# A change to a kernel

A Trainium2 kernel in raw Bass. Each change is traced through the code before it is run; then its result is given, and at the end why.

## The inputs

From the reference program:

~~~python
kernel_name = 'mk_perceiver_d1_seqx_r4_9c2898'
~~~

The reference program's inputs, by name, type and shape:

~~~text
x: float32 [16, 64, 1024]
ctx_4096: float32 [16, 1024, 1024]
L0_xattn_x1_scale: float32 [1]
L0_xattn_x1_zp: float32 [1]
L0_xattn_x2_scale: float32 [1]
L0_xattn_x2_zp: float32 [1]
L0_attn_Wqkv: float32 [1024, 1088]
L0_attn_Wo: float32 [1024, 1024]
L0_ffn_weight: float32 [1024, 1024]
L0_ffn_bias: float32 [1024]
L0_ffn_gate_w: float32 [8, 1024]
L0_ffn_in_channel_scale: float32 [8, 1024]
L0_ffn_out_channel_scale: float32 [8, 1024]
~~~

## The kernel

This version passes the check below. Parts that the changes do not touch are left out, as marked.

~~~python
from contextlib import ExitStack
import numpy as np
import concourse.bass as bass
from concourse import mybir
F32 = mybir.dt.float32
F16 = mybir.dt.float16
BF16 = mybir.dt.bfloat16
FP8 = mybir.dt.float8e4
I16 = mybir.dt.int16
I32 = mybir.dt.int32
ALU = mybir.AluOpType
ACT = mybir.ActivationFunctionType
AX = mybir.AxisListType
P = 128
B, S, H = 16, 64, 1024
TILES = B * S // P
NH, D = 32, 32
NQKV = NH * D + 2 * D
KT = H // P
E = 8
HALF = 512
EPS = 1e-5
# ... lines 23 to 28 stand in the diff
def alibi_table():
    base = 2.0 ** (-2.0 ** (-(np.log2(NH) - 3)))
    slopes = (base ** np.arange(1, NH + 1, dtype=np.float64)).astype(np.float32)
    pos = np.arange(S, dtype=np.float32)
# ... lines 33 to 36 left out
class Step:
    T_ORDER = [("M", "PT00"), ("M", "PT01"), ("M", "PT10"), ("M", "PT11"), ("M", "Ta0"), ("M", "Ta1"),
               ("F", "T10"), ("F", "T11"), ("M", "T20"), ("M", "T21"), ("F", "Tk"), ("M", "rl"),
               ("F", "Tq0"), ("N", "T0"), ("F", "Tq1"), ("M", "rT"), ("M", "is0"), ("M", "is1")]
    def __init__(self, i, j, offset, used):
        self.i, self.j, self.offset, self.used = i, j, offset, used
        fixed = isinstance(i, int)
        self.next = not fixed or i + 1 < TILES
        self.front = not fixed or 0 <= i < TILES
        self.middle = not fixed or 1 <= i <= TILES
        self.back = not fixed or i >= 2
        has = {"N": self.next, "F": self.front, "M": self.middle}
        self.names = [n for r, n in self.T_ORDER if has[r]]
    def parity(self, ahead=0):
# ... lines 51 to 58 stand in the diff
        return (self.used[0] + self.names.index(name)) // 2 + self.used[1]
    def last_bank(self, back):
# ... lines 61 to 63 left out
def plain_step(i):
    n = 0
    for k in range(-1, i):
        has = {"N": k + 1 < TILES, "F": 0 <= k < TILES, "M": 1 <= k <= TILES}
        n += sum(has[r] for r, _ in Step.T_ORDER)
    return Step(i, 0, i, (n, 0))
def loop_step(j, offset):
    first, per = plain_step(1).used[0], len(Step.T_ORDER) // 2
    return Step(j * 2 + offset, j, offset, (first, (j * 2 + (offset - 1)) * per))
class Chain:
    def __init__(self, e, sem, per_round):
        self.e, self.sem, self.per_round = e, sem, per_round
        self.n, self.rounds = 0, 0
    def link(self, ins):
        ins.then_inc(self.sem, 1)
        self.n += 1
# ... lines 80 to 96 stand in the diff
        chain.n, chain.rounds = start + rounds * chain.per_round, 0
    for i in range(TILES - 1, TILES + 2):
        second_half(plain_step(i))
        if i < TILES + 1:
# ... lines 101 to 104 left out
def build(nc, x, context, s1_in, z1_in, s2_in, z2_in, wqkv, wo, w_t, bias, gate_t, in_scale,
          out_scale, alibi, part_mask, out):
    ctx = ExitStack()
    with ctx:
        def sb(name, shape, dt):
            return ctx.enter_context(nc.sbuf_tensor(name, shape, dt))
        def sem(name):
            return ctx.enter_context(nc.semaphore(name))
# ... lines 113 to 115 left out
        alibi_sb = sb("alibi_sb", [P, NH // 2 * S], F32)
        bias_sb = sb("bias_sb", [P, H], F32)
        gate_sb = sb("gate_sb", [P, KT, E], F32)
        insc = sb("insc", [4 * E, H], F16)
        outsc = sb("outsc", [4 * E, H], F16)
# ... lines 121 to 123 left out
        mask_sb = sb("mask_sb", [4 * E, 2], F32)
# ... lines 125 to 128 left out
        (qS1, qZ1, qS2, qZ2) = (quant[:, k:k + 1] for k in range(4))
        qpar = sb("qpar", [P, 10], F32)
        (qR1, qR2, qZi, qF, qZ2s, qS12, qC, qKf, qT1, qT2) = (qpar[:, k:k + 1] for k in range(10))
# ... lines 132 to 135 left out
        X = [sb(f"X{k}", [P, H], F32) for k in range(2)]
        X2 = sb("X2", [P, H], F32)
# ... lines 138 to 142 left out
        ln2T = sb("ln2T", [P, KT, P], F32)
        attT = [sb(f"attT_{p}", [P, KT, P], F16) for p in ("hi", "lo")]
# ... lines 145 to 148 left out
        Pr = sb("Pr", [P, 2, NH // 2 * S], F32)
        PT = [sb(f"PT_{p}", [P, 2, HALF], F16) for p in ("hi", "lo")]
        tok = sb("tok", [P, H], F32)
# ... lines 152 to 158 left out
        rs = sb("rs", [P, 4], F32)
        rstack = sb("rstack", [P, 4, E], F16)
        rT = sb("rT", [4 * E, P], F16)
        C = ctx.enter_context(nc.psum_tensor("C", [P, 2, HALF], F32))
        T = ctx.enter_context(nc.psum_tensor("T", [P, 2, HALF], F32))
# ... lines 164 to 169 stand in the diff
        s_out = sem("s_out")
        s_init = sem("s_init")
        s_prep = sem("s_prep")
        s_prepa = sem("s_prepa")
# ... lines 174 to 201 left out
        s_an = sem("s_an")
        s_Ta = sem("s_Ta")
        s_tahi = sem("s_tahi")
# ... lines 205 to 222 left out
        s_free = [sem(f"s_free{k}") for k in range(2)]
# ... lines 224 to 232 left out
        pieces = {0: [("qkv", k) for k in range(KT)],
                  1: [("wo", k) for k in range(KT // 2)] + [("ffn", k) for k in range(KT // 2)]}
        def uses(t, c):
            more = 0 if isinstance(t, int) and t == 0 else 2 if isinstance(t, int) and t == 1 else 4
            return t * 2 + (c // RING + more)
        def subtract_max(e, s, h, b):
            rows = Pr[:, b, h * HALF:(h + 1) * HALF].rearrange("p (g k) -> p g k", k=S)
# ... lines 240 to 245 stand in the diff
            def load_piece(slot, use, dst, src):
                at_least(e, s_rf[slot], use)
                e.dma_start(dst, src).then_inc(s_ld[slot], 16)
            e.dma_start(quant[:, 0:1], s1_in.rearrange("(o c) -> o c", o=1).broadcast_to([P, 1]))\
# ... lines 250 to 252 left out
            e.dma_start(quant[:, 2:3], s2_in.rearrange("(o c) -> o c", o=1).broadcast_to([P, 1]))\
                .then_inc(s_quant, 16)
            e.dma_start(quant[:, 3:4], z2_in.rearrange("(o c) -> o c", o=1).broadcast_to([P, 1]))\
                .then_inc(s_quant, 16)
# ... lines 257 to 276 stand in the diff
                            dst, src = ring[:, slot, 0:NQKV], wqkv_v[:, k, :]
                        else:
# ... lines 279 to 291 stand in the diff
                                     fill=1.0, base=0, pattern=[[-1, P]], channel_multiplier=1))
            for m in (*kbd, *vbd):
                link(e.memset(m[:, :, :], 0.0))
# ... lines 295 to 299 left out
            def inv_std(k, t, factor):
# ... lines 301 to 303 left out
                e.tensor_tensor(rstd[k][:, 2:3], rstd[k][:, 1:2], consts[:, factor:factor + 1],
                                ALU.mult).then_inc(s_rstd[k], 1)
            def first_half(s):
                if s.middle:
                    subtract_max(e, s, 0, 1)
                    subtract_max(e, s, 1, 1)
                for n in range(2):
                    if s.back:
                        cols = slice(n * HALF, (n + 1) * HALF)
                        e.wait_ge(s_fe, (s.i - 2) * 2 + n + 1)
                        if n == 0:
                            e.wait_ge(s_x2b, s.i - 1)
                        e.tensor_tensor(X2[:, cols], X2[:, cols], XL[:, cols], ALU.add).then_inc(s_y, 1)
            def second_half(s):
                if s.front:
# ... lines 319 to 329 stand in the diff
                    e.wait_ge(s_row, s.i + 2)
                    nx = X[s.parity(1)]
                    e.tensor_tensor(nx[:, :], nx[:, :], rowsum[:, 1:2].broadcast_to([P, H]), ALU.add)\
                        .then_inc(s_xc, 1)
            run_steps(e, first_half, second_half, chain)
        @block.scalar
        def _(e):
            def hi_part(dst, src, scale, done):
                e.activation(dst, src, ACT.Identity, scale=scale).then_inc(done, 1)
            def load_x(s):
                at_least(e, s_x2, s.i * 2)
                e.dma_start(X[s.parity(1)][:, :], x_v[bass.ds(s.i + 1, 1)].rearrange("o p h -> (o p) h"))\
                    .then_inc(s_x[s.parity(1)], 16)
            def conv(t, c):
                slot, use = c % RING, uses(t, c)
                e.wait_ge(s_ld[slot], (use + 1) * 16)
# ... lines 346 to 355 stand in the diff
                        dst, src, f, sc = Wqkv[0][:, k, :], ring[:, slot, 0:NQKV], ACT.Identity, C_W
                    else:
                        src = ring[:, slot, :].rearrange("p (k n) -> p k n", k=2)
                        dst = (Wo[0] if kind == "wo" else sgn)[:, 2 * k:2 * k + 2, :]
                        f, sc = (ACT.Identity, C_W) if kind == "wo" else (ACT.Sign, 1.0)
                    if kind == "ffn":
                        e.activation(dst, src, f, scale=sc, saturate=False).then_inc(s_rf[slot], 1)
                    else:
                        e.activation(dst, src, f, scale=sc).then_inc(s_whi, 1)
            def exp(s, h, b):
# ... lines 366 to 368 left out
                e.activation(Pr[:, b, cols], Pr[:, b, cols], ACT.Exp).then_inc(s_exp, 1)
# ... lines 370 to 378 left out
            def store(s):
                t = s.i - 2
                e.wait_ge(s_y, t * 2 + 2)
                e.dma_start(out_v[bass.ds(t, 1)].rearrange("o p h -> (o p) h"), X2[:, :])\
                    .then_inc(s_out, 16)
            def pt_hi(s, h, b):
                n = (s.i - 1) * 4 + 2 * h + b
# ... lines 386 to 397 stand in the diff
                if c == 0:
                    at_least(e, s_ffn, (s.i - 1) * 2)
                hi_part(T16[0][:, 4 * c:4 * c + 4, :].rearrange("p k t -> p (k t)"),
                        T[:, s.bank(f"T1{c}"), :], 1.0, s_t1hi)
# ... lines 402 to 406 left out
            def kv_copy(s):
                e.wait_ge(s_qkv, s.i * 3 + 1)
                at_least(e, s_Tq, s.i * 3)
                e.activation(q_sb[:, H:].rearrange("p (r d) -> p r d", r=4),
                             C[:, 0, 0:D].unsqueeze(1).broadcast_to([P, 4, D]), ACT.Identity,
                             scale=dq).then_inc(s_q, 1)
                at_least(e, s_pv, s.i * 4)
                for b in range(2):
                    for h in range(2):
                        last = e.activation(vbd[0][h * S:(h + 1) * S, b, h * D:(h + 1) * D],
                                            C[b * S:(b + 1) * S, 0, D:2 * D], ACT.Identity, scale=dq)
                last.then_inc(s_vhi, 1)
# ... lines 419 to 437 left out
            def t0_copy(s):
# ... lines 439 to 441 left out
                e.activation(aT[:, :, :].rearrange("p k t -> p (k t)"), T[:, bank, :].bitcast(BF16),
                             ACT.Identity).then_inc(s_free[bank], 1)
            def router_exp(s):
                m = s.i - 1
                e.wait_ge(s_nmx, m + 1)
                e.activation(rt[:, E:2 * E], rt[:, 0:E], ACT.Exp, bias=rs[:, 0:1]).then_inc(s_rexp, 1)
# ... lines 448 to 453 left out
            def xs_hi(s, c):
                m = s.i - 1
                e.wait_ge(s_xs, m * 2 + c + 1)
                if c == 0 and s.front:
                    e.wait_ge(s_qkv, s.i * 3 + 3)
# ... lines 459 to 469 stand in the diff
                    conv(s.i, 6)
                if b:
# ... lines 472 to 479 left out
                if f:
                    conv(s.i, 7)
# ... lines 482 to 516 stand in the diff
                    t2_copy(s, 0)
# ... lines 518 to 524 stand in the diff
                if f:
# ... lines 526 to 538 stand in the diff
            chain = Chain(e, s_dve, 2 * LINKS)
            link = chain.link
            def lo_part(dst, src, hi, scale, done):
                if scale == 1.0:
                    e.tensor_tensor(dst, src, hi, ALU.subtract).then_inc(done, 1)
                else:
# ... lines 545 to 558 stand in the diff
            link(e.tensor_tensor(qT1, qF, zfrac[:, 0, 0:1], ALU.subtract))
# ... lines 560 to 580 stand in the diff
                        hi, lo, src = Wqkv[0][:, k, :], Wqkv[1][:, k, :], ring[:, slot, 0:NQKV]
                    else:
                        hi, lo = (w[:, 2 * k:2 * k + 2, :] for w in Wo)
                        src = ring[:, slot, :].rearrange("p (k n) -> p k n", k=2)
                    lo_part(lo, src, hi, C_W, s_rf[slot])
            def stats(k, src, waits):
# ... lines 587 to 591 left out
            def norm(k, t, src, ins_done):
                e.wait_ge(s_rstd[k], t + 1)
# ... lines 594 to 600 stand in the diff
                else:
# ... lines 602 to 607 stand in the diff
                                accum_out=rowsum[:, 0:1]).then_inc(s_a, 1)
                e.wait_ge(s_a, t + 1)
                e.tensor_scalar(rowsum[:, 1:2], rowsum[:, 0:1], qKf, qC, ALU.add, ALU.mult)\
                    .then_inc(s_row, 1)
            def stats0(s):
                e.wait_ge(s_x[s.parity(1)], (s.pair(1) + 1) * 16)
                stats(0, X[s.parity(1)], lambda h: None)
            def clip(t, c):
                slot = c % RING
                e.wait_ge(s_rf[slot], uses(t, c) + 1)
                at_least(e, s_ctx, t * 4 + c // 2 - 1)
                e.tensor_scalar(b16[:, slot, :, :].rearrange("p k n -> p (k n)"), i16[:, c % 2, :],
                                -128.0, 127.0, ALU.max, ALU.min).then_inc(s_clip, 1)
            def x1(s):
                src = X[s.parity()]
                e.wait_ge(s_ctx, s.i * 4 + 4)
                e.wait_ge(s_xc, s.i + 1)
                e.scalar_tensor_tensor(src[:, :], C[:, :, :].rearrange("p a n -> p (a n)"), qS12,
                                       src[:, :], ALU.mult, ALU.add).then_inc(s_x1, 1)
# ... lines 627 to 638 left out
            def v_lo(s):
                e.wait_ge(s_vhi, s.i + 1)
                for b in range(2):
                    for h in range(2):
                        at = (slice(h * S, (h + 1) * S), b, slice(h * D, (h + 1) * D))
                        last = e.scalar_tensor_tensor(vbd[1][at], C[b * S:(b + 1) * S, 0, D:2 * D],
                                                      1.0 / (C_W * C_LN), vbd[0][at],
                                                      ALU.mult, ALU.subtract)
                last.then_inc(s_v, 1)
            def q_lo(s, c):
                e.wait_ge(s_qhi, s.i * 3 + (c + 1) % 3 + 1)
                if c < 2:
                    bank = s.bank(f"Tq{c}")
                    hi, lo = (t[:, :, 4 * c:4 * c + 4, :].rearrange("p b g t -> p g b t") for t in qT)
                    lo_part(lo, T[:, bank, :].rearrange("p (g b t) -> p g b t", b=2, t=S), hi, 1.0,
                            s_free[bank])
                else:
                    bank = s.bank("Tk")
                    for j in range(4):
                        at = (slice(32 * j, 32 * j + 32), slice(None), slice(S * j, S * j + S))
                        last = e.tensor_tensor(kbd[1][at], T[32 * j:32 * j + 32, bank, 0:P]
                                               .rearrange("p (b k) -> p b k", b=2), kbd[0][at],
                                               ALU.subtract)
# ... lines 662 to 667 stand in the diff
                                       ALU.mult, ALU.add).then_inc(s_stt, 1)
            def row_max(s, h, b):
                e.wait_ge(s_stt, (s.i - 1) * 4 + 2 * h + b + 1)
                e.tensor_reduce(mx[:, b, 8 * h:8 * h + 8], Pr[:, b, h * HALF:(h + 1) * HALF]
                                .rearrange("p (g k) -> p g k", k=S), AX.X, ALU.max).then_inc(s_mx, 1)
            def pt_lo(s, h, b):
                bank = s.bank(f"PT{h}{b}")
                e.wait_ge(s_pthi, (s.i - 1) * 4 + 2 * h + b + 1)
                lo_part(PT[1][:, b, :], T[:, bank, :], PT[0][:, b, :], 1.0, s_free[bank])
            def attn_rows(s, h, b):
                n = (s.i - 1) * 4 + 2 * h + b
                e.wait_ge(s_pv, n + 1)
                at_least(e, s_an, n)
                u = R[:, 2 * b + h, 0:4 * UNITS].rearrange("p (u w) -> p u w", w=UNITS)
                link(e.reciprocal(rcp[:, :, :], u[:, :, 2 * D:UNITS]))
                o = tok[:, (2 * b + h) * 256:(2 * b + h + 1) * 256]
                e.tensor_tensor(o.rearrange("p (u h d) -> p u h d", u=4, h=2),
# ... lines 685 to 696 stand in the diff
                e.wait_ge(s_wo, m * 2 + n + 1)
                at_least(e, s_out, m * 16)
                cols = slice(n * HALF, (n + 1) * HALF)
                e.scalar_tensor_tensor(X2[:, cols], R[:, n, :], 1.0 / (C_W * C_ATT), src[:, cols],
                                       ALU.mult, ALU.add).then_inc(s_x2, 1)
            def stats2(s):
                stats(2, X2, lambda h: e.wait_ge(s_x2, (s.i - 1) * 2 + h + 1))
            def norm2(s):
# ... lines 705 to 709 left out
                norm(2, m, X2, lambda ins: ins.then_inc(s_xl2, 1))
            def router_max(s):
                m, bank = s.i - 1, s.bank("rl")
                e.wait_ge(s_rl, m + 1)
                e.tensor_copy(rt[:, 0:E], T[:, bank, 0:E]).then_inc(s_free[bank], 1)
                e.wait_ge(s_free[bank], s.turn("rl") + 1)
                e.tensor_reduce(rs[:, 0:1], rt[:, 0:E], AX.X, ALU.max, negate=True).then_inc(s_nmx, 1)
# ... lines 717 to 737 left out
            def result(s, n):
# ... lines 739 to 742 left out
                e.scalar_tensor_tensor(XL[:, cols], R[:, 2 + n, :], 1.0 / C_XS, XL[:, cols],
                                       ALU.mult, ALU.mult).then_inc(s_fe, 1)
            def first_half(s):
                f, m, b = s.front, s.middle, s.back
                if m:
                    row_max(s, 0, 0)
                    subtract_max(e, s, 0, 0)
# ... lines 750 to 848 stand in the diff
                return bank
            def emptied(s, name):
                e.wait_ge(s_free[s.bank(name)], s.turn(name) + 1)
# ... lines 852 to 855 left out
            def t0(s):
# ... lines 857 to 859 left out
                for k in range(KT):
                    last = e.transpose(T[:, bank, :].bitcast(BF16)[:, k * P:(k + 1) * P],
                                       rows[:, k, :], ident_b[:, :])
                last.then_inc(s_T0, 1)
            def context(t, pair, s=None):
# ... lines 865 to 869 left out
                def products(k, lhs, first, last):
                    for n in range(2):
                        for b in range(2):
                            ins = e.matmul(C[b * S:(b + 1) * S, n, :], lhs(b),
# ... lines 874 to 884 left out
            def transposes(s, name, blocks, done):
                bank = bank_for(s, name)
                for n, src in enumerate(blocks):
                    last = e.transpose(T[:, bank, n * P:(n + 1) * P], src, ident[:, :])
                last.then_inc(done, 1)
            def t1(s):
                e.wait_ge(s_xl1, s.i + 1)
                for c in range(2):
# ... lines 893 to 913 stand in the diff
                if c < 2:
# ... lines 915 to 918 left out
            def scores(s, h, b):
# ... lines 920 to 925 left out
                for half in range(2):
                    pair = 2 * h + half
                    lhs = [t[:, b, 2 * pair:2 * pair + 2, :].rearrange("p g t -> p (g t)") for t in qT]
                    last = split_product(R[:, 2 * b + h, half * 256:(half + 1) * 256],
                                         lhs, [k[:, b, :] for k in kbd], True, True)
                last.then_inc(s_sc, 1)
# ... lines 932 to 939 left out
            def pv(s, h, b):
# ... lines 941 to 950 left out
                for n in range(4):
                    dst = R[:, 2 * b + h, n * UNITS:(n + 1) * UNITS]
# ... lines 953 to 970 stand in the diff
                if k == KT - 1:
                    last.then_inc(s_wo, 1)
# ... lines 973 to 978 left out
            def router(s):
# ... lines 980 to 982 left out
                for k in range(KT):
                    last = e.matmul(T[:, bank, 0:E], ln2T[:, k, :], gate_sb[:, k, :],
                                    start=k == 0, stop=k == KT - 1)
                last.then_inc(s_rl, 1)
# ... lines 987 to 992 left out
            def inscale(s, c):
                bank = bank_for(s, f"is{c}")
# ... lines 995 to 1001 stand in the diff
                                    start=True, stop=True)
                last.then_inc(s_is, 1)
            def outscale(s, n):
                bank = s.last_bank(1 - n)
                e.wait_ge(s_free[bank], s.turns_before(bank))
                if s.middle:
                    e.wait_ge(s_stt, (s.i - 1) * 4 + 2 + n)
                elif n == 0:
                    e.wait_ge(s_x2, TILES * 2)
                ins = e.matmul(R[:, n, :], rT[:, :], outsc[:, n * HALF:(n + 1) * HALF],
                               start=True, stop=True)
                if n == 1:
                    ins.then_inc(s_os, 1)
            def ffn(s, n, ks):
                for k in ks:
                    for part in range(2):
                        last = e.matmul(R[:, 2 + n, :], T16[part][:, k, :],
                                        sgn[:, k, n * HALF:(n + 1) * HALF],
# ... lines 1020 to 1026 stand in the diff
                    outscale(s, 0)
                    ffn(s, 0, low)
# ... lines 1029 to 1038 left out
                    pt(s, 1, 0)
                    pt(s, 1, 1)
# ... lines 1041 to 1080 stand in the diff
                if f:
                    tq(s, 1)
# ... lines 1083 to 1107 left out
    high = (np.arange(4 * E) // E % 2 == 0).astype(np.float32)
# ... lines 1109 to 1117 left out
~~~

## The check

Each version is built for the chip and then run in the instruction-level simulator with its race detector on. The run must end, and the outputs must be finite and agree with the reference within bounds. A version can fail by a data race, a semaphore race, a deadlock, NaN or inf, wrong values, a read of memory that it has not written, or a refusal by the build. The simulator fills memory that was never written with NaN and refuses most reads of bytes that still belong to an earlier tile.

## Change 1, to the kernel above

~~~diff
--- before.py
+++ after.py
@@ -23,6 +23,7 @@
 NEG_INF = -1e30
 SCALE = float(D) ** -0.5
 C_W, C_LN, C_ATT, C_XS = 256.0, 1024.0, 16.0, 16.0
+FILL = 4
 ITEMS = 8
 RING = 4
 UNITS = 66
@@ -51,8 +52,8 @@
         return (self.offset + ahead) % 2
     def pair(self, ahead=0):
         return self.j + (self.offset + ahead) // 2
-    def is_step(self, i):
-        return isinstance(self.i, int) and self.i == i
+    def is_step(self, *steps):
+        return isinstance(self.i, int) and self.i in steps
     def bank(self, name):
         return (self.used[0] + self.names.index(name)) % 2
     def turn(self, name):
@@ -80,17 +81,17 @@
         self.e.wait_ge(self.sem, self.rounds + self.n)
 def run_steps(e, first_half, second_half, chain=None):
     second_half(plain_step(-1))
-    first_half(plain_step(0))
-    second_half(plain_step(0))
-    first_half(plain_step(1))
-    rounds = (TILES - 2) // 2
+    for i in range(FILL):
+        first_half(plain_step(i))
+        second_half(plain_step(i)) if i < FILL - 1 else None
+    rounds = (TILES - FILL) // 2
     start = chain.n if chain else 0
     with e.Fori(0, rounds) as j:
         if chain:
             chain.rounds = j * chain.per_round
         for u in range(2):
-            second_half(loop_step(j, 1 + u))
-            first_half(loop_step(j, 2 + u))
+            second_half(loop_step(j, FILL - 1 + u))
+            first_half(loop_step(j, FILL + u))
         if chain:
             assert chain.n - start == chain.per_round, chain.n - start
     if chain:
@@ -164,6 +165,8 @@
         R = ctx.enter_context(nc.psum_tensor("R", [P, 4, HALF], F32))
         s_quant = sem("s_quant")
         s_const = sem("s_const")
+        s_bias = sem("s_bias")
+        s_warm = sem("s_warm")
         s_ld = [sem(f"s_ld{k}") for k in range(RING)]
         s_rf = [sem(f"s_rf{k}") for k in range(RING)]
         s_x = [sem(f"s_x{k}") for k in range(2)]
@@ -240,6 +243,10 @@
             e.wait_ge(s_mx, (s.i - 1) * 4 + 2 * h + b + 1)
             e.tensor_tensor(rows, rows, mx[:, b, 8 * h:8 * h + 8].unsqueeze(2).broadcast_to([P, 8, S]),
                             ALU.subtract).then_inc(s_sub[b], 1)
+        def attT_half(part, h):
+            return attT[part][:, 4 * h:4 * h + 4, :].rearrange("p g (b t) -> p b g t", b=2)
+        in_raw = X2[0:4 * E, :]
+        out_raw = ln2T[0:4 * E, :, :].rearrange("p k t -> p (k t)")
         block = ctx.enter_context(nc.Block())
         @block.sync
         def _(e):
@@ -257,20 +264,15 @@
             def first_half(s):
                 if not s.front:
                     return
+                if s.is_step(1):
+                    e.dma_start(bias_sb[:, :], bias.rearrange("(o n) -> o n", o=1)
+                                .broadcast_to([P, H])).then_inc(s_bias, 16)
                 for c in range(ITEMS):
                     pair, b = divmod(c, 2)
                     src = ctx_v[bass.ds(s.i * 2 + b, 1), :, pair * 2 * H:(pair + 1) * 2 * H]
                     load_piece(c % RING, uses(s.i, c), ring[:, c % RING, :],
                                src.rearrange("o p n -> (o p) n"))
-                if s.is_step(0):
-                    for dst, src in ((alibi_sb[:, :], alibi), (mask_sb[:, :], part_mask),
-                                     (bias_sb[:, :], bias.rearrange("(o n) -> o n", o=1).broadcast_to([P, H])),
-                                     (gate_sb[:, :, :], gate_t.rearrange("(k p) e -> p k e", p=P))):
-                        e.dma_start(dst, src).then_inc(s_const, 16)
-                    for k in range(4):
-                        e.dma_start(Pr[k * E:(k + 1) * E, 0, :], in_scale).then_inc(s_const, 16)
-                        e.dma_start(Pr[k * E:(k + 1) * E, 1, :], out_scale).then_inc(s_const, 16)
-                if any(s.is_step(i) for i in pieces):
+                if s.is_step(*pieces):
                     for n, (kind, k) in enumerate(pieces[s.i]):
                         slot = n % RING
                         if kind == "qkv":
@@ -279,13 +281,21 @@
                             dst = ring[:, slot, :].rearrange("p (k n) -> p k n", k=2)
                             src = (wo_v if kind == "wo" else wt_v)[:, 2 * k:2 * k + 2, :]
                         load_piece(slot, uses(s.i, ITEMS - 1) + 1 + n // RING, dst, src)
+                if s.is_step(0):
+                    for dst, src in ((alibi_sb[:, :], alibi), (mask_sb[:, :], part_mask),
+                                     (gate_sb[:, :, :], gate_t.rearrange("(k p) e -> p k e", p=P))):
+                        e.dma_start(dst, src).then_inc(s_const, 16)
+                    for dst, src in ((in_raw, in_scale), (out_raw, out_scale)):
+                        for k in range(4):
+                            e.dma_start(dst[k * E:(k + 1) * E, :], src).then_inc(s_const, 16)
             run_steps(e, first_half, lambda s: None)
             e.wait_ge(s_out, 16 * TILES)
-        ALL_CONST = 16 * (4 + 8)
+        ALL_CONST = 16 * (3 + 8)
         @block.gpsimd
         def _(e):
             chain = Chain(e, s_pool, 12)
             link = chain.link
+            e.memset(rs[:, 3:4], 0.0).then_inc(s_warm, 1)
             for m in (ident, ident_b, ident_h):
                 link(e.memset(m[:, :], 0.0))
                 link(e.affine_select(out=m[:, :], in_=m[:, :], compare_op=ALU.not_equal,
@@ -319,11 +329,11 @@
                     inv_std(1, s.i, 3)
                 if s.middle:
                     inv_std(2, s.i - 1, 2)
-                    if s.is_step(1):
-                        e.wait_ge(s_const, ALL_CONST)
                 if s.next:
                     inv_std(0, s.i + 1, 2)
                 if s.middle:
+                    if s.is_step(1):
+                        e.wait_ge(s_bias, 16)
                     e.wait_ge(s_xl2, s.i)
                     e.tensor_tensor(X2[:, :], X2[:, :], bias_sb[:, :], ALU.add).then_inc(s_x2b, 1)
                 if s.next:
@@ -346,10 +356,10 @@
                 at_least(e, s_clip, t * ITEMS + c - 1)
                 e.activation(i16[:, c % 2, :], ring[:, slot, :], ACT.Identity, scale=qR2,
                              bias=qZ2s).then_inc(s_rf[slot], 1)
-            def weights(s, wanted):
+            def weights(s, wanted, first=0, count=KT):
                 for n, (kind, k) in enumerate(pieces[s.i]):
                     slot = n % RING
-                    if kind != wanted:
+                    if kind != wanted or not first <= k < first + count:
                         continue
                     e.wait_ge(s_ld[slot], (uses(s.i, ITEMS - 1) + 2 + n // RING) * 16)
                     if kind == "qkv":
@@ -386,12 +396,12 @@
                 e.wait_ge(s_PT, n + 1)
                 at_least(e, s_pv, n - 1)
                 hi_part(PT[0][:, b, :], T[:, s.bank(f"PT{h}{b}"), :], 1.0, s_pthi)
-            def ta_hi(s, b):
+            def ta_hi(s, h):
                 m = s.i - 1
-                e.wait_ge(s_Ta, m * 2 + b + 1)
+                e.wait_ge(s_Ta, m * 2 + h + 1)
                 at_least(e, s_wo, m * 2)
-                e.activation(attT[0][:, :, b * S:(b + 1) * S],
-                             T[:, s.bank(f"Ta{b}"), :].rearrange("p (g t) -> p g t", t=S),
+                e.activation(attT_half(0, h), T[:, s.bank(f"Ta{h}"), :]
+                             .rearrange("p (b g t) -> p b g t", b=2, t=S),
                              ACT.Identity, scale=C_ATT).then_inc(s_tahi, 1)
             def t1_hi(s, c):
                 e.wait_ge(s_T1, s.i * 2 + c + 1)
@@ -459,11 +469,14 @@
                 if c == 0 and not s.front:
                     e.wait_ge(s_ffn, m * 2)
                 hi_part(T16[0][:, 4 * c:4 * c + 4, :], ln2T[:, 4 * c:4 * c + 4, :], 1.0, s_xshi)
-            e.wait_ge(s_prep, 1)
             def prepare_scales():
                 e.wait_ge(s_const, ALL_CONST)
-                e.activation(insc[:, :], Pr[0:4 * E, 0, :], ACT.Identity).then_inc(s_prepa, 1)
-                e.activation(outsc[:, :], Pr[0:4 * E, 1, :], ACT.Identity).then_inc(s_prepa, 1)
+                e.activation(insc[:, :], in_raw, ACT.Identity).then_inc(s_prepa, 1)
+                e.activation(outsc[:, :], out_raw, ACT.Identity).then_inc(s_prepa, 1)
+            e.wait_ge(s_warm, 1)
+            e.activation(rs[:, 2:3], rs[:, 3:4], ACT.Identity)
+            load_x(plain_step(-1))
+            e.wait_ge(s_prep, 1)
             def first_half(s):
                 f, m, b = s.front, s.middle, s.back
                 if f:
@@ -482,35 +495,42 @@
                 if m:
                     pt_hi(s, 1, 0)
                     pt_hi(s, 1, 1)
-                if s.is_step(0):
-                    prepare_scales()
-                    weights(s, "qkv")
+                if m:
+                    ta_hi(s, 0)
                 if s.is_step(1):
-                    weights(s, "wo")
-                if m:
-                    ta_hi(s, 0)
+                    weights(s, "wo", 0, 2)
+                if m:
                     ta_hi(s, 1)
+                if s.is_step(1):
+                    weights(s, "wo", 2, 2)
                 if b:
                     store(s)
+            def second_half(s):
+                f, m, n = s.front, s.middle, s.next
+                late = s.is_step(0, 1)
+                early = n and not late
+                if early:
+                    conv(s.i + 1, 0)
+                    conv(s.i + 1, 1)
+                    conv(s.i + 1, 2)
+                if s.is_step(0):
+                    load_x(s)
+                    weights(s, "qkv", 0, KT // 2)
+                if f:
+                    t1_hi(s, 0)
+                    t1_hi(s, 1)
+                if s.is_step(0):
+                    weights(s, "qkv", KT // 2)
+                if f:
+                    kv_copy(s)
+                if n and not s.is_step(-1, 0):
+                    load_x(s)
                 if s.is_step(1):
                     weights(s, "ffn")
-            def second_half(s):
-                f, m, n = s.front, s.middle, s.next
-                if n:
-                    conv(s.i + 1, 0)
-                    conv(s.i + 1, 1)
+                if early:
+                    conv(s.i + 1, 3)
                     if f:
-                        conv(s.i + 1, 2)
-                if f:
-                    t1_hi(s, 0)
-                    t1_hi(s, 1)
-                    kv_copy(s)
-                if n:
-                    load_x(s)
-                    if not f:
-                        conv(s.i + 1, 2)
-                    conv(s.i + 1, 3)
-                    conv(s.i + 1, 4)
+                        conv(s.i + 1, 4)
                 if f:
                     q_copy(s, 0)
                 if m:
@@ -518,7 +538,7 @@
                     t2_copy(s, 1)
                 if f:
                     q_hi(s, 2)
-                if n:
+                if early and f:
                     conv(s.i + 1, 5)
                 if m:
                     router_exp(s)
@@ -526,13 +546,29 @@
                     q_hi(s, 0)
                 if n:
                     t0_copy(s)
+                if s.is_step(-1):
+                    conv(s.i + 1, 4)
+                    conv(s.i + 1, 5)
                 if f:
                     q_copy(s, 1)
+                if late:
+                    conv(s.i + 1, 0)
+                    conv(s.i + 1, 1)
+                if f:
                     q_hi(s, 1)
+                if s.is_step(0):
+                    prepare_scales()
                 if m:
                     rt_copy(s)
+                if late:
+                    conv(s.i + 1, 2)
+                if m:
                     xs_hi(s, 0)
                     xs_hi(s, 1)
+                if late:
+                    conv(s.i + 1, 3)
+                    conv(s.i + 1, 4)
+                    conv(s.i + 1, 5)
             run_steps(e, first_half, second_half)
         @block.vector
         def _(e):
@@ -545,14 +581,15 @@
                     e.scalar_tensor_tensor(dst, src, scale, hi, ALU.mult, ALU.subtract)\
                         .then_inc(done, 1)
             e.wait_ge(s_quant, 4 * 16)
+            link(e.reciprocal(qR2, qS2))
+            link(e.tensor_scalar(qZ2s, qZ2, -128.0, None, ALU.add))
+            e.tensor_tensor(qS12, qS1, qS2, ALU.mult).then_inc(s_prep, 1)
+            e.wait_ge(s_prep, 1)
             link(e.reciprocal(qR1, qS1))
-            link(e.reciprocal(qR2, qS2))
             link(e.tensor_scalar(zi32[:, :], qZ1, 0.0, 255.0, ALU.max, ALU.min))
             link(e.tensor_copy(qZi, zi32[:, :]))
             link(e.tensor_tensor(qF, qZi, qZ1, ALU.subtract))
             link(e.tensor_scalar(zflag[:, :], qF, 0.0, None, ALU.not_equal))
-            link(e.tensor_scalar(qZ2s, qZ2, -128.0, None, ALU.add))
-            link(e.tensor_tensor(qS12, qS1, qS2, ALU.mult))
             link(e.scalar_tensor_tensor(qC, qZ2s, -1.0, qS12, ALU.mult, ALU.mult))
             link(e.tensor_scalar(qKf, qF, float(H), None, ALU.mult))
             link(e.tensor_copy(zfrac[:, 0, :], qF.broadcast_to([P, S])))
@@ -560,21 +597,19 @@
             link(e.tensor_copy(zfrac[:, 1, :], qT1.broadcast_to([P, S])))
             link(e.tensor_tensor(qT2, qT1, zfrac[:, 1, 0:1], ALU.subtract))
             e.tensor_copy(zfrac[:, 2, :], qT2.broadcast_to([P, S])).then_inc(s_prep, 1)
-            e.wait_ge(s_prep, 1)
+            e.wait_ge(s_prep, 2)
             def prepare_scales():
-                for k, sc in enumerate((insc, outsc)):
+                for k, (raw, sc) in enumerate(((in_raw, insc), (out_raw, outsc))):
                     e.wait_ge(s_prepa, k + 1)
-                    link(e.tensor_tensor(Pr[0:4 * E, k, :], Pr[0:4 * E, k, :], sc[:, :], ALU.subtract))
-                    link(e.tensor_scalar(Pr[0:4 * E, k, :], Pr[0:4 * E, k, :], mask_sb[:, 1:2], None,
-                                         ALU.mult))
-                    ins = e.scalar_tensor_tensor(sc[:, :], sc[:, :], mask_sb[:, 0:1],
-                                                 Pr[0:4 * E, k, :], ALU.mult, ALU.add)
+                    link(e.tensor_tensor(raw, raw, sc[:, :], ALU.subtract))
+                    link(e.tensor_scalar(raw, raw, mask_sb[:, 1:2], None, ALU.mult))
+                    ins = e.scalar_tensor_tensor(sc[:, :], sc[:, :], mask_sb[:, 0:1], raw,
+                                                 ALU.mult, ALU.add)
                     ins.then_inc(s_prep, 1)
-                e.wait_ge(s_prep, 3)
-            def weights(s):
+            def weights(s, first=0, count=KT):
                 for n, (kind, k) in enumerate(pieces[s.i]):
                     slot = n % RING
-                    if kind == "ffn":
+                    if kind == "ffn" or not first <= k < first + count:
                         continue
                     e.wait_ge(s_whi, {0: 0, 1: KT}[s.i] + n + 1)
                     if kind == "qkv":
@@ -594,7 +629,7 @@
                 ins = e.tensor_scalar(XL[:, :], src[:, :], mv[k][:, 0:1], rstd[k][:, 2:3],
                                       ALU.subtract, ALU.mult)
                 ins_done(ins)
-            def norm0(s):
+            def norm0(s, between=lambda: None):
                 src, t = X[s.parity(1)], s.i + 1
                 if s.middle:
                     e.wait_ge(s_T2, s.i * 2)
@@ -602,6 +637,7 @@
                     at_least(e, s_T1, s.i * 2 + 2)
                 norm(0, t, src, link)
                 link(e.tensor_scalar(aq[:, :], XL[:, :], qR1, qZ1, ALU.mult, ALU.add))
+                between()
                 link(e.tensor_scalar(aq[:, :], aq[:, :], 0.0, 255.0, ALU.max, ALU.min))
                 at_least(e, s_T0, t)
                 e.tensor_scalar(a16[:, :], aq[:, :], qZi, None, ALU.subtract, ALU.add,
@@ -662,6 +698,8 @@
                     last.then_inc(s_free[bank], 1)
             def scores_in(t, h, b):
                 e.wait_ge(s_sc, t * 4 + 2 * h + b + 1)
+                if isinstance(t, int) and t == 0:
+                    e.wait_ge(s_const, ALL_CONST)
                 at_least(e, s_PT, t * 4)
                 cols = slice(h * HALF, (h + 1) * HALF)
                 e.scalar_tensor_tensor(Pr[:, b, cols], R[:, 2 * b + h, :], SCALE, alibi_sb[:, cols],
@@ -685,12 +723,15 @@
                                 u[:, :, 0:2 * D].rearrange("p u (h d) -> p u h d", h=2),
                                 rcp[:, :, :].unsqueeze(3).broadcast_to([P, 4, 2, D]),
                                 ALU.mult).then_inc(s_an, 1)
-            def ta_lo(s, b):
-                bank = s.bank(f"Ta{b}")
-                e.wait_ge(s_tahi, (s.i - 1) * 2 + b + 1)
-                lo_part(attT[1][:, :, b * S:(b + 1) * S],
-                        T[:, bank, :].rearrange("p (g t) -> p g t", t=S),
-                        attT[0][:, :, b * S:(b + 1) * S], C_ATT, s_free[bank])
+            def ta_lo(s, h):
+                bank = s.bank(f"Ta{h}")
+                e.wait_ge(s_tahi, (s.i - 1) * 2 + h + 1)
+                for b in range(2):
+                    last = e.scalar_tensor_tensor(
+                        attT_half(1, h)[:, b, :, :],
+                        T[:, bank, b * 256:(b + 1) * 256].rearrange("p (g t) -> p g t", t=S),
+                        C_ATT, attT_half(0, h)[:, b, :, :], ALU.mult, ALU.subtract)
+                last.then_inc(s_free[bank], 1)
             def x2(s, n):
                 m = s.i - 1
                 src = X[s.parity(-1)]
@@ -750,99 +791,117 @@
                     row_max(s, 0, 1)
                     scores_in(s.i - 1, 1, 1)
                     row_max(s, 1, 0)
+                    pt_lo(s, 0, 0)
+                    pt_lo(s, 0, 1)
                     subtract_max(e, s, 1, 0)
                     row_max(s, 1, 1)
-                if f:
-                    clip(s.i, 5)
-                if m:
-                    pt_lo(s, 0, 0)
-                    pt_lo(s, 0, 1)
                 if b:
                     result(s, 0)
                 if m:
                     attn_rows(s, 0, 0)
                     attn_rows(s, 0, 1)
                 if f:
-                    clip(s.i, 6)
+                    clip(s.i, 5)
                 if m:
                     pt_lo(s, 1, 0)
                     pt_lo(s, 1, 1)
+                    ta_lo(s, 0)
                 if b:
                     result(s, 1)
+                if f:
+                    clip(s.i, 6)
+                    clip(s.i, 7)
                 if m:
                     attn_rows(s, 1, 0)
-                if s.is_step(0):
-                    clip(s.i, 7)
-                    prepare_scales()
-                    weights(s)
-                if s.is_step(1):
                     attn_rows(s, 1, 1)
-                    clip(s.i, 7)
-                    weights(s)
-                    ta_lo(s, 0)
-                    ta_lo(s, 1)
-                elif m:
-                    ta_lo(s, 0)
-                    attn_rows(s, 1, 1)
-                    if f:
-                        clip(s.i, 7)
-                    ta_lo(s, 1)
             def second_half(s):
                 f, m, n = s.front, s.middle, s.next
-                if n:
+                late = s.is_step(0, 1)
+                early = n and not late
+                if s.is_step(-1):
+                    stats0(s)
+                    norm0(s)
+                if early:
                     clip(s.i + 1, 0)
                 if f:
                     x1(s)
-                if n:
+                if s.is_step(1):
+                    weights(s, 0, 2)
+                if m:
+                    ta_lo(s, 1)
+                if s.is_step(0):
+                    weights(s, 0, 2)
+                if early:
                     clip(s.i + 1, 1)
                 if f:
                     norm1(s)
+                if s.is_step(0):
+                    weights(s, 2, 2)
+                if s.is_step(1):
+                    weights(s, 2, 2)
                 if m:
                     x2(s, 0)
                 if f:
                     t1_lo(s, 0)
                     t1_lo(s, 1)
+                if s.is_step(0):
+                    weights(s, 4, 4)
                 if m:
                     x2(s, 1)
                     stats2(s)
                 if f:
                     v_lo(s)
-                if n:
+                if early:
                     clip(s.i + 1, 2)
                 if m:
                     norm2(s)
-                if n:
+                if n and not s.is_step(-1):
                     stats0(s)
+                if early:
                     clip(s.i + 1, 3)
-                if n:
-                    norm0(s)
-                if f:
+                if n and not s.is_step(-1):
+                    norm0(s, lambda: q_lo(s, 2))
+                elif f:
                     q_lo(s, 2)
                 if m:
                     router_max(s)
                     router_probs(s)
                 if f:
                     q_lo(s, 0)
-                if n:
+                if late:
+                    clip(s.i + 1, 0)
+                    clip(s.i + 1, 1)
+                if early:
                     clip(s.i + 1, 4)
                 if f:
                     q_lo(s, 1)
                     scores_in(s.i, 0, 0)
                     scores_in(s.i, 0, 1)
+                if s.is_step(0):
+                    prepare_scales()
+                if late:
+                    clip(s.i + 1, 2)
                 if m:
                     xs(s, 0)
                     xs(s, 1)
                     xs_lo(s, 0)
                     xs_lo(s, 1)
+                if late:
+                    clip(s.i + 1, 3)
                 if f:
                     scores_in(s.i, 1, 0)
+                if late:
+                    clip(s.i + 1, 4)
             run_steps(e, first_half, second_half, chain)
         @block.tensor
         def _(e):
             e.wait_ge(s_init, 1)
-            e.wait_ge(s_prep, 1)
+            e.wait_ge(s_prep, 2)
             uneven = e.alloc_register("uneven")
             e.reg_load(uneven, zflag[0:1, 0:1])
+            low, high = range(KT // 2), range(KT // 2, KT)
+            def k_low(ks):
+                return ks[0] == 0
             def bank_for(s, name):
                 bank = s.bank(name)
                 at_least(e, s_free[bank], s.turn(name))
@@ -893,21 +952,20 @@
                     transposes(s, f"T1{c}", [XL[:, k * P:(k + 1) * P] for k in range(4 * c, 4 * c + 4)],
                                s_T1)
             def qkv(s, n, ks=range(KT)):
-                if n == 2:
+                if n == 2 and k_low(ks):
                     emptied(s, "T10")
                     emptied(s, "T11")
                     e.wait_ge(s_x1, s.i + 1)
-                    if s.is_step(0):
-                        for slot in range(RING):
-                            e.wait_ge(s_rf[slot], 4)
-                if n == 0:
+                if n == 0 and k_low(ks):
                     at_least(e, s_an, s.i * 4)
                 dst = (R[:, 2, :], R[:, 3, :], C[:, 0, 0:2 * D])[n]
                 cols = slice(n * HALF, min((n + 1) * HALF, NQKV))
                 for k in ks:
+                    if s.is_step(0) and n == 2:
+                        e.wait_ge(s_rf[k % RING], 3 + k // RING)
                     last = split_product(dst, [t[:, k, :] for t in T16], [w[:, k, cols] for w in Wqkv],
                                          k == 0, k == KT - 1)
-                if k == KT - 1:
+                if ks[-1] == KT - 1:
                     last.then_inc(s_qkv, 1)
             def tq(s, c):
                 e.wait_ge(s_q, s.i * 3 + (c + 1) % 3 + 1)
@@ -953,18 +1011,20 @@
                     lhs = [p[:, b, n * P:(n + 1) * P] for p in PT]
                     last = split_product(dst, lhs, [v[:, b, :] for v in vbd], True, True)
                 last.then_inc(s_pv, 1)
-            def ta(s, b):
-                e.wait_ge(s_an, (s.i - 1) * 4 + b + 3)
-                transposes(s, f"Ta{b}", [tok[:, b * HALF + n * P:b * HALF + (n + 1) * P]
-                                         for n in range(4)], s_Ta)
-            def project(s, n, ks=range(KT)):
-                if n == 0:
+            def ta(s, h):
+                e.wait_ge(s_an, (s.i - 1) * 4 + 2 * h + 2)
+                transposes(s, f"Ta{h}", [tok[:, b * HALF + n * P:b * HALF + (n + 1) * P]
+                                         for b in range(2) for n in (2 * h, 2 * h + 1)], s_Ta)
+            def project(s, n, ks):
+                if k_low(ks) and n == 0:
                     emptied(s, "Ta0")
+                if k_low(ks) and n == 1:
+                    e.wait_ge(s_an, (s.i - 1) * 4 + 3)
+                if not k_low(ks) and n == 0:
                     emptied(s, "Ta1")
-                    if s.is_step(1):
-                        for slot in range(RING):
-                            e.wait_ge(s_rf[slot], 7)
                 for k in ks:
+                    if s.is_step(1) and n == 0:
+                        e.wait_ge(s_rf[k // 2], 7)
                     last = split_product(R[:, n, :], [t[:, k, :] for t in attT],
                                          [w[:, k, n * HALF:(n + 1) * HALF] for w in Wo],
                                          k == 0, k == KT - 1)
@@ -995,7 +1055,7 @@
                 if c == 0:
                     emptied(s, "rT")
                     if s.is_step(1):
-                        e.wait_ge(s_prep, 3)
+                        e.wait_ge(s_prep, 4)
                 for k in range(4):
                     at = (4 * c + k) * P
                     last = e.matmul(T[:, bank, k * P:(k + 1) * P], insc[:, at:at + P], rT[:, :],
@@ -1020,7 +1080,6 @@
                                         start=k == 0 and part == 0, stop=k == KT - 1 and part == 1)
                 if k == KT - 1:
                     last.then_inc(s_ffn, 1)
-            low, high = range(KT // 2), range(KT // 2, KT)
             def first_half(s):
                 f, m, b = s.front, s.middle, s.back
                 if b:
@@ -1041,40 +1100,49 @@
                 if b:
                     ffn(s, 1, high)
                 if m:
+                    ta(s, 0)
                     pv(s, 1, 0)
-                    ta(s, 0)
+                if f:
+                    context(s.i, 2)
+                if m:
                     pv(s, 1, 1)
                 if f:
-                    context(s.i, 2)
-                if m:
+                    context(s.i, 3)
+                if m:
+                    project(s, 0, low)
                     ta(s, 1)
-                if f:
-                    context(s.i, 3)
-                if m:
-                    project(s, 0)
                     project(s, 1, low)
+                    project(s, 0, high)
             def second_half(s):
                 f, m, n = s.front, s.middle, s.next
                 if f:
                     t1(s)
                 if m:
                     project(s, 1, high)
-                if f:
+                if s.is_step(0):
+                    for k in range(KT):
+                        for c in (2, 0, 1):
+                            qkv(s, c, [k])
+                elif f:
                     qkv(s, 2)
                     qkv(s, 0)
                 if m:
                     t2(s)
                 if f:
-                    qkv(s, 1, low)
+                    if not s.is_step(0):
+                        qkv(s, 1, low[:1])
                     tq(s, 2)
+                    if not s.is_step(0):
+                        qkv(s, 1, low[1:])
                 if m:
                     router(s)
                 if f:
                     tq(s, 0)
+                if f and not s.is_step(0):
                     qkv(s, 1, high[:1])
                 if n:
                     t0(s)
-                if f:
+                if f and not s.is_step(0):
                     qkv(s, 1, high[1:])
                 if n:
                     context(s.i + 1, 0, s)
~~~

### Trace

1. Hunks in order.
- `FILL=4`, `is_step(*steps)`; `run_steps` peels four first halves, leaving 2 loop rounds.
- New `s_bias`, `s_warm`; `attT_half`, `in_raw` (X2 rows 0-31), `out_raw` (ln2T rows 0-31).
- Sync: bias load moves to step 1, constants after the qkv pieces, scales land in X2/ln2T; `ALL_CONST` is 16*11.
- Pool: memset of `rs[:,3:4]`; `s_bias` wait replaces the `ALL_CONST` wait.
- Scalar: partial `weights`, `ta_hi` by h, warm activation, early `load_x`, reordered convs.
- Vector: `s_prep` split into 1 and 2, partial `weights`, `between` in `norm0`, `scores_in` const wait, `ta_lo` by h, reordered halves.
- Tensor: per-k `s_rf` waits, split `project`, interleaved qkv in step 0, `ta` by h, `s_prep` 2 and 4.

2. Do the peeled steps cover everything? TILES is 8. Plain: second -1, first 0, ..., first 3. Loop j=0,1: second 3,4,5,6 and first 4,5,6,7. Tail: second 7, first 8, second 8, first 9, second 9. Turns: `plain_step(1).used` is (7,0), and `loop_step(0,3)` gives (7,18), i.e. (7+idx)//2+18, equal to (43+idx)//2 for plain step 3 (7+36=43). Bank parity agrees since 36 is even. `pair` is i//2 in both forms. Chain links per step are unchanged, since `ta_lo`, `q_lo` and partial `weights` use no link. Coverage is right.

3. Constants. Sync issues alibi, mask, gate (3) and 2*4 scale pieces: 11 increments of 16, matching `ALL_CONST`. Alibi: `scores_in` at t=0 is always plain and now waits for it. Gate reaches TensorE through `s_stt` and the chain after it. Mask: Vector has passed the same wait before `prepare_scales`. Bias: Pool waits `s_bias` 16 in step 1, and sync issues that load first in step 1. All are written before read.

4. Are X2 and ln2T free as scratch? The first X2 write is `x2` in Vector's second_half(1), later on the same queue than `prepare_scales` of step 0. ScalarE's raw reads precede `s_prepa`, which Vector waits for. ln2T is first overwritten by T2 copies, which follow `norm2` of step 1. `inscale` waits `s_prep` 4: 1 (qS12), 2 (zfrac), 3, 4 (scales). The count fits.

5. Preparation order. `qR2`, `qZ2s` are linked before `s_prep` 1, which Scalar waits for before conv. `qS12` is covered by Vector's `wait_ge(s_prep, 1)` before `qC` reads it. TensorE waits 2 before reading `zflag`. The warm activation reads `rs[:,3:4]` after `s_warm`; its `rs[:,2:3]` write precedes later ScalarE increments Vector depends on, and the Trainium skill states ScalarE is strict FIFO. Closed.

6. Per-slot counts. Step 0: slot 0 sees conv 0, conv 4, lo qkv0 (3), lo qkv4 (4); `3 + k // RING` gives 3 then 4. Reload of the slot waits for the previous count, so no foreign increment can meet it. Step 1: 4 + 2 convs + wo lo = 7, and `s_rf[k // 2]` for k=0..7 names slots 0..3. Tile 2 loads wait for 8, after the Sign pieces. Agrees.

7. attT layout. `ta(h)` blocks are b=0,1 with n=2h,2h+1, so T columns read (b, 4 values of g, 64). `attT_half` gives k=4h..4h+3 as (b, g, t); shapes [128,2,4,64] match. Rows for h come from `attn_rows(h,0..1)`: `s_an` 2h+2 is 2 and 4. `project` low uses k 0..3 after Ta0; high waits Ta1. R[1] is last read by h=1,b=0, the third attn_rows, hence the wait of 3. Correct data.

8. Does step 1 lock? TensorE: context 3, `project(0, low)` waits wo 0,1. Vector reaches `weights(s, 0, 2)` after `x1`, which needs only context 3 and Pool. Then TensorE `ta(1)` feeds Scalar `ta_hi(1)`, Vector `ta_lo(1)`, `norm1`, `weights(2,2)`, which frees `project(0, high)`. Scalar's second wo pair precedes its second half. `load_x` waits x2, which needs project only; ffn pieces follow it. `sgn` precedes `xs_hi` on Scalar's queue, and ffn needs T16. No cycle.

9. Step 0 interleave. `qkv(2,[0])` waits T10/T11 freed and x1; groups sit in separate banks C0, R2, R3. Vector's `weights(4,4)` follows `t1_lo`; Scalar converts qkv 4..7 after `t1_hi`. `s_qkv` rises in order 2,0,1 because only `ks[-1] == 7` increments. `kv_copy` at count 1 therefore reads finished n=2. No lock.

10. Late convs. Scalar conv(1,0), conv(1,1) precede q_hi(1); Vector clips 0,1 precede q_lo(1); TensorE's context 0 precedes tq(1). Conv 2 needs clip 0, conv 5 needs clip 3; clip 3 and clip 4 stand in order. In step -1 clip 4 needs context(0,0), which needs `t0_copy`; convs 4, 5 come after that copy. Closed.

11. `between`: `q_lo(s, 2)` before a16 completes. Its `q_hi(2)` needs tq(2), which TensorE issues before t0, and Scalar's earlier convs 3, 4 need clips 1 and 2, already passed. No dependence on T0.

12. First half: clip 5 now follows attn_rows(0,1), and Scalar conv 7 waits for clip 5. Nothing stands between conv 7 and `pt_hi(s, 1, 0)`, and the rest of the half is shown, so `pt_hi(0,*)` must lie among the eight unprinted lines before conv 7; pv(0,*) must likewise precede pt(1,*). Thus attn_rows(0,*) do not depend on conv 7. `ta_lo(0)` before `result(s, 1)` needs ta(0), before pv(1,1), on TensorE. Is pt_lo(0,*) before subtract_max(1,0) safe? It needs pt_hi(0,*) ahead of exp(1,0) on Scalar; that order is unprinted, and nothing printed contradicts it.

13. PSUM: T banks still alternate in T_ORDER, and each `bank_for` waits `s_free`. R reuse keeps `s_an`/`s_fe` ordering, with result(1) before attn_rows(1,1). No unordered pair appears.

14. Weighing: counts, layouts and first writes all agree. The riskiest new access is `project(0, low)` reading attT and wo early, closed by `emptied(s, "Ta0")` and `s_rf[k // 2]` at 7. The remaining doubt is a hang through the unprinted Scalar order of step 12. The forecast is a pass.

Verdict before the run: it passes the check (chance of passing: 77 in 100).

### Result

The version passed the check.

## Why change 1 passed

A near version deadlocked:

~~~text
DeadlockException: Deadlock detected!
simulate(): machine quiescent with 33 timeline(s) still parked — deadlock:
  core 0 I-121: parked on SemWait { wait: SyncWait { sync_type: semaphore, id: 108, ant_name: Some("s_rf0"), wait_mode: sem_ge_imm, wait_value: Some(7), wait_reg: None }, receive_overhead_ns: 0 }
  core 0 I-2539: parked on SemWait { wait: SyncWait { sync_type: semaphore, id: 108, ant_name: Some("s_rf0"), wait_mode: sem_ge_imm, wait_value: Some(7), wait_reg: None }, receive_overhead_ns: 29 }
[cut]
~~~

From that version to this one:

~~~diff
--- before.py
+++ after.py
@@ -24,4 +24,5 @@
 SCALE = float(D) ** -0.5
 C_W, C_LN, C_ATT, C_XS = 256.0, 1024.0, 16.0, 16.0
+FILL = 4
 ITEMS = 8
 RING = 4
@@ -81,8 +82,8 @@
 def run_steps(e, first_half, second_half, chain=None):
     second_half(plain_step(-1))
-    first_half(plain_step(0))
-    second_half(plain_step(0))
-    first_half(plain_step(1))
-    rounds = (TILES - 2) // 2
+    for i in range(FILL):
+        first_half(plain_step(i))
+        second_half(plain_step(i)) if i < FILL - 1 else None
+    rounds = (TILES - FILL) // 2
     start = chain.n if chain else 0
     with e.Fori(0, rounds) as j:
@@ -90,6 +91,6 @@
             chain.rounds = j * chain.per_round
         for u in range(2):
-            second_half(loop_step(j, 1 + u))
-            first_half(loop_step(j, 2 + u))
+            second_half(loop_step(j, FILL - 1 + u))
+            first_half(loop_step(j, FILL + u))
         if chain:
             assert chain.n - start == chain.per_round, chain.n - start
~~~

The place most likely to break was step 1's weight split. The change moves Vector's `weights(s, 0, 2)` and `weights(s, 2, 2)` and Scalar's `weights(s, "ffn")` from step 1's first half into its second half. Each is guarded by `s.is_step(1)`, which requires `isinstance(self.i, int)`, so a step built by `loop_step` never runs them.

With `FILL = 4`, `run_steps` issues second halves -1 to 2 through `plain_step`, and the loop starts at `loop_step(j, FILL - 1 + u)`, step 3. So step 1's low parts are made. `s_rf[0]` then gets 4 increments from tile 0's convs and the qkv lo parts, two from tile 1's convs and one from the wo lo part: 7, the value `project` waits for.

The near version began its loop at `loop_step(j, 1 + u)`, so second half 1 was a loop step and the guards were false: `s_rf0` stopped at 6. Its message shows two waits on `s_rf0` for 7. They are likely TensorE's `e.wait_ge(s_rf[k // 2], 7)` and the sync queue's load of ffn piece 0, whose use is 5 + 1 + 1 = 7. The message names no engine.

In the kernel before the change, this work stood in first half 1, already plain. The rule comes from the code; the message fits it.

The trace in hindsight. The forecast was right. Step 2 listed the peeled halves, and steps 6 and 8 counted `s_rf` to 7 and followed the wo parts through Vector's second half, which is where the real risk lay. None of them says that those parts run only because second half 1 is now a `plain_step`; step 2 checked coverage, turns and parity, not `is_step`. Step 12 rested on the unprinted Scalar lines before conv 7, and its placing of `pt_hi(0,*)` there is an inference. The pass settles that no hang arises there in the simulator. It does not settle the chip: not run.

To carry over. When once-only work guarded by a test for a fixed step number moves to another half of a software-pipelined loop, check that this half of that step is still peeled and not issued by the loop; otherwise the semaphore increments it owes never come.
